# A change to a kernel

A Trainium2 kernel in raw Bass. Each change is traced through the code before it is run; then its result is given, and at the end why.

## The inputs

From the reference program:

~~~python
kernel_name = 'mk_adaln_d1_jaxref_r8_e971c3'
~~~

The reference program's inputs, by name, type and shape:

~~~text
L0_attn_x: float32 [1, 2048, 256]
L0_attn_w_qa: float32 [256, 96]
L0_attn_q_a_norm_w: float32 [96]
L0_attn_w_qb: float32 [96, 3072]
L0_attn_w_kva: float32 [256, 128]
L0_attn_kv_a_norm_w: float32 [64]
L0_attn_w_kvb: float32 [64, 4096]
L0_attn_w_o: float32 [2048, 256]
L0_ffn_w_gate: float32 [256, 8]
L0_ffn_wi_0: float32 [8, 256, 128]
L0_ffn_wi_1: float32 [8, 256, 128]
L0_ffn_wo: float32 [8, 128, 256]
L0_c: float32 [1, 256]
L0_wmod: float32 [256, 1536]
~~~

## The kernel

This version passes the check below. Parts that the changes do not touch are left out, as marked.

~~~python
import math
from contextlib import ExitStack
import numpy as np
import concourse.bass as bass
import concourse.mybir as mybir
F32 = mybir.dt.float32
F32R = mybir.dt.float32r
BF16 = mybir.dt.bfloat16
F16 = mybir.dt.float16
U32 = mybir.dt.uint32
ACT = mybir.ActivationFunctionType
ALU = mybir.AluOpType
AXX = mybir.AxisListType.X
P = 128
S, D = 2048, 256
H, QL, KVL = 16, 96, 64
DN, DR, DV = 128, 64, 128
E, M = 8, 128
NT = S // P
NP = H // 2
KD = D // P
BT = 4
NB = NT // BT
BW = BT * P
SCALE = 1.0 / math.sqrt(DN + DR)
LN_EPS, RMS_EPS = 1e-5, 1e-6
MASKED = -1.0e30
P_SHIFT = 10 * math.log(2.0)
NG = NT // BT
# ... lines 30 to 32 left out
FIRST = []
# ... lines 34 to 37 left out
NC = len(CHUNKS)
FIRST.append(NC)
S_RING, P_RING, PT_RING, MX_RING = 5, 8, 5, 8
# ... lines 41 to 64 left out
def use_of(s):
    turn, at = divmod(s - FIRST[1], NC)
    return turn * NU + USE["t", FIRST[1] + at]
# ... lines 68 to 81 left out
def adaln_block_kernel(nc, x, w_qa, q_norm, w_qb, w_kva, kv_norm, w_kvb, w_o, w_gate, wi_0, wi_1, wo, c, wmod,
                       cos_t, sin_t, cos_k, sin_k, out):
    stack = ExitStack()
    def sb(scope, name, shape, dt=F32):
        return scope.enter_context(nc.sbuf_tensor(name, shape, dt))
    def sem(name):
        return stack.enter_context(nc.semaphore(name))
    with stack:
        bank = [stack.enter_context(nc.psum_tensor(f"bank{n}", [P, BW], F32)) for n in range(8)]
        lat = sb(stack, "lat", [P, NT, H * KVL])
        w_vo = sb(stack, "w_vo", [P, NP, D])
        rowsum = sb(stack, "rowsum", [P, NT, H + 2, 4])
# ... lines 94 to 100 stand in the diff
        kt_a_lo = sb(attn, "kt_a_lo", [P, S], F32R)
        kt_b_hi = sb(attn, "kt_b_hi", [P, S], F32R)
        kt_b_lo = sb(attn, "kt_b_lo", [P, S], F32R)
        ql_hi = sb(attn, "ql_hi", [QL, NG, BT, P], F32R)
        ql_lo = sb(attn, "ql_lo", [QL, NG, BT, P], F32R)
        values = sb(attn, "values", [P, NT, 2 * KVL], F16)
        cos2 = sb(attn, "cos2", [P, S])
# ... lines 108 to 110 left out
        wq_dram = nc.dram_tensor("wq_parts", (2, NP + 1, QL, 3 * P), F32, kind="Internal").ap()
# ... lines 112 to 115 left out
def prepare(nc, sb, sem, k):
    bank, lat, ident, modc, gates, neg_half = k["bank"], k["lat"], k["ident"], k["modc"], k["gates"], k["neg_half"]
    turnstile = k["turnstile"]
    w_vo, wq_dram, values, ident16, mask16 = k["w_vo"], k["wq_dram"], k["values"], k["ident16"], k["mask16"]
    kt = [(k["kt_a_hi"], k["kt_a_lo"]), (k["kt_b_hi"], k["kt_b_lo"]), (k["ql_hi"], k["ql_lo"])]
    with ExitStack() as own:
        flat = lat[:, :, :].rearrange("p t n -> p (t n)")
        ends = np.cumsum([0, H * (DN + DR), H * (DN + DV), H * D, KD * 6 * D, NT * DR, NT * DR]).tolist()
        wqb, wkvb, wov, wm, ck, sk = (flat[:, a:b] for a, b in zip(ends[:-1], ends[1:]))
        wqb = wqb[0:QL].rearrange("p (h n) -> p h n", h=H)
        wkvb = wkvb[0:KVL].rearrange("p (h n) -> p h n", h=H)
        wov = wov.rearrange("p (h n) -> p h n", h=H)
        wm = wm.rearrange("p (k n) -> p k n", k=KD)
        ck = ck.rearrange("p (t n) -> p t n", t=NT)
        sk = sk.rearrange("p (t n) -> p t n", t=NT)
        xs = sb(own, "xs", [P, NT, D])
        wa = sb(own, "wa", [P, KD, QL + KVL + DR])
        qnw = sb(own, "qnw", [QL, 1])
        kvnw = sb(own, "kvnw", [KVL, 1])
        wqb_t = sb(own, "wqb_t", [P, H, QL])
        wk_t = sb(own, "wk_t", [P, H, KVL])
        wv_t = sb(own, "wv_t", [P, H, KVL])
        wq_hi = sb(own, "wq_hi", [QL, NP, 3 * P], F32R)
        wq_lo = sb(own, "wq_lo", [QL, NP, 3 * P], F32R)
# ... lines 140 to 148 stand in the diff
        gate_place, xn_place, ht_place = (w[:, :, :].rearrange("p h n -> p (h n)") for w in (wv_t, wqb_t, wk_t))
        sign = gate_place[:, 0:2 * D].rearrange("p (a n) -> p a n", a=2)
        size = gate_place[:, 2 * D:4 * D].rearrange("p (a n) -> p a n", a=2)
        xn = xn_place[:, 0:BT * D].rearrange("p (t n) -> p t n", t=BT)
        qn = xn_place[:, BT * D:BT * (D + QL)].rearrange("p (t n) -> p t n", t=BT)
        ht = ht_place.rearrange("p (k n) -> p k n", k=KD)
        n_kk = BT * (2 * KVL + DR)
        kk = gate_place[:, 0:n_kk].rearrange("p (t n) -> p t n", t=BT)
        krot = gate_place[:, n_kk:n_kk + BT * DR].rearrange("p (t n) -> p t n", t=BT)
        ld_mod, ld_x, ld_qb, ld_kvb = sem("ld_mod"), sem("ld_x"), sem("ld_qb"), sem("ld_kvb")
        ld_o, ld_a, ld_rope, consts, wq_out = sem("ld_o"), sem("ld_a"), sem("ld_rope"), sem("consts"), sem("wq_out")
        silu_c, crep_ok, mod_mm, mod_ok, gate_ok = (sem(n) for n in ("silu_c", "crep_ok", "mod_mm", "mod_ok", "gate_ok"))
        gate_in, gate_parts, wscaled, wt_mm = sem("gate_in"), sem("gate_parts"), sem("wscaled"), sem("wt_mm")
# ... lines 162 to 169 stand in the diff
                return wqb_t[:, 4 * g:4 * g + 4, :], bank[g][:, :].rearrange("p (h n) -> p h n", h=4)[:, :, 0:QL]
            n = 4 + g if kind == "k" else 6 + g
            to = wk_t if kind == "k" else wv_t
            return to[:, 8 * g:8 * g + 8, :], bank[n][:, :].rearrange("p (h n) -> p h n", h=8)
        even, odd = (wqb.rearrange("p (g two) n -> p g two n", two=2)[:, :, :, DN:].rearrange(
            "p g two (i e) -> p g two i e", e=2)[:, :, :, :, e] for e in range(2))
        def pair_cols(w, at, e):
            return w[:, :, at:at + DR].rearrange("p g (i e) -> p g i e", e=2)[:, :, :, e]
        moves = []
        for at, hd in ((KVL, 0), (P, 1)):
            moves += [(at, 0, even[:, :, hd], 1.0), (at, 1, odd[:, :, hd], 1.0)]
        for at, hd in ((2 * P, 1), (2 * P + DR, 0)):
            moves += [(at, 0, odd[:, :, hd], -1.0), (at, 1, even[:, :, hd], 1.0)]
# ... lines 183 to 189 stand in the diff
                "p (j two n) -> p j two n", two=2, n=KVL)[:, :, hd, :]
        with nc.Block() as block:
            @block.sync
            def _(sp):
                for kd in range(KD):
                    sp.dma_start(ccol[:, kd:kd + 1], k["c"][0, kd * P:kd * P + P].rearrange("(p a) -> p a", a=1)).then_inc(ld_mod, 16)
                sp.dma_start(wm, k["wmod"].rearrange("(k p) n -> p k n", p=P)).then_inc(ld_mod, 16)
                sp.dma_start(qnw[:, :], k["q_norm"].rearrange("(p a) -> p a", a=1)).then_inc(ld_qb, 16)
                sp.dma_start(wqb, k["w_qb"].rearrange("p (h n) -> p h n", h=H)).then_inc(ld_qb, 16)
                sp.dma_start(wa[:, :, 0:QL], k["w_qa"].rearrange("(k p) n -> p k n", p=P)).then_inc(ld_a, 16)
                sp.dma_start(wa[:, :, QL:], k["w_kva"].rearrange("(k p) n -> p k n", p=P)).then_inc(ld_a, 16)
# ... lines 201 to 209 left out
            def _(pool):
                pool.memset(ident[:, :], 0.0).then_inc(consts, 1)
                pool.memset(ident16[:, :], 0.0).then_inc(consts, 1)
                pool.memset(mask16[:, :], 0.0).then_inc(consts, 1)
                pool.memset(neg_half[:, :], -0.5).then_inc(consts, 1)
                pool.wait_ge(consts, 4)
                for m in (ident, ident16):
                    pool.affine_select(out=m[:, :], in_=m[:, :], compare_op=ALU.not_equal, fill=1.0, base=0,
# ... lines 218 to 233 stand in the diff
                    pool.tensor_tensor(out=vb[:, :, KVL:], in0=kk[:, :, 0:KVL], in1=vb[:, :, 0:KVL],
                                       op=ALU.subtract).then_inc(vl_ok, 1)
            @block.scalar
            def _(act):
                act.dma_start(xs[:, :, :], k["x"].rearrange("a (t p) d -> p (a t) d", p=P)).then_inc(ld_x, 16)
                act.dma_start(kvnw[:, :], k["kv_norm"].rearrange("(p a) -> p a", a=1)).then_inc(ld_kvb, 16)
                act.dma_start(wkvb, k["w_kvb"].rearrange("p (h n) -> p h n", h=H)).then_inc(ld_kvb, 16)
                act.dma_start(ck[:, :, :], k["cos_k"].rearrange("(t p) n -> p t n", p=P)).then_inc(ld_rope, 16)
                act.dma_start(sk[:, :, :], k["sin_k"].rearrange("(t p) n -> p t n", p=P)).then_inc(ld_rope, 16)
                for half in range(2):
                    act.dma_start(k["cos2"][half * DR:half * DR + DR, :], k["cos_t"]).then_inc(ld_rope, 16)
                    act.dma_start(k["sin2"][half * DR:half * DR + DR, :], k["sin_t"]).then_inc(ld_rope, 16)
                act.wait_ge(ld_mod, 16 * (KD + 1))
                act.activation(csilu[:, :], ccol[:, :], ACT.Silu).then_inc(silu_c, 1)
                for n, (kind, g) in enumerate(groups):
                    if n % 2 == 0:
                        act.wait_ge(wt_mm, n + 1)
                        to, of = group_out(kind, g)
                        act.activation(to, of, ACT.Copy).then_inc(wt_a, 1)
                act.wait_ge(wscaled, 2)
                for at, e, of, sgn in moves:
                    act.activation(pair_cols(wq_hi, at, e), of, ACT.Copy, scale=sgn).then_inc(wqh_ok, 1)
                for g in range(2):
                    act.wait_ge(abs_mm, g + 1)
                    for hd in range(2):
# ... lines 259 to 280 stand in the diff
                dve.wait_ge(ld_kvb, 32)
                dve.tensor_scalar(wkvb, wkvb, kvnw[:, :], None, ALU.mult).then_inc(wscaled, 1)
                dve.wait_ge(ld_qb, 32)
                dve.tensor_scalar(wqb, wqb, qnw[:, :], SCALE, ALU.mult, ALU.mult).then_inc(wscaled, 1)
                dve.wait_ge(mod_mm, 1)
                dve.tensor_copy(modc[:, :, :], bank[0][:, 0:4 * KD].rearrange("p (j k) -> p j k", k=KD)).then_inc(mod_ok, 1)
                dve.wait_ge(mod_ok, 1)
                odd_rows = modc[:, :, :].rearrange("p (a two) k -> p a two k", two=2)[:, :, 1, :]
                dve.tensor_scalar(odd_rows, odd_rows, 1.0, None, ALU.add).then_inc(mod_ok, 1)
                dve.wait_ge(mod_mm, 2)
                dve.tensor_copy(gates[:, :, :].rearrange("p a n -> p (a n)"), bank[1][:, :]).then_inc(gate_in, 1)
                dve.wait_ge(gate_in, 1)
                dve.tensor_scalar(sign[:, :, :], gates[:, :, :], 0.0, 2.0, ALU.is_ge, ALU.mult).then_inc(gate_parts, 1)
                dve.scalar_tensor_tensor(out=size[:, :, :], in0=gates[:, :, :], scalar=-1.0, in1=gates[:, :, :],
                                         op0=ALU.mult, op1=ALU.max).then_inc(gate_parts, 1)
# ... lines 296 to 298 left out
                dve.scalar_tensor_tensor(out=gates[:, :, :], in0=sign[:, :, :], scalar=-1.0, in1=size[:, :, :],
                                         op0=ALU.add, op1=ALU.mult).then_inc(gate_ok, 1)
                for n, (kind, g) in enumerate(groups):
                    if n % 2 == 1:
                        dve.wait_ge(wt_mm, n + 1)
                        to, of = group_out(kind, g)
                        dve.tensor_copy(to, of).then_inc(wt_v, 1)
                for n, (at, e, of, sgn) in enumerate(moves):
                    dve.wait_ge(wqh_ok, n + 1)
                    hi = pair_cols(wq_hi, at, e).bitcast(F32)
                    dve.scalar_tensor_tensor(out=pair_cols(wq_lo, at, e), in0=of, scalar=sgn, in1=hi, op0=ALU.mult,
                                             op1=ALU.subtract).then_inc(wql_ok, 1)
                for g in range(2):
                    for hd in range(2):
                        dve.wait_ge(wqh_ok, len(moves) + 2 * g + 2)
                        to, of = abs_view(wq_lo, g, hd)
                        hi, _ = abs_view(wq_hi, g, hd)
                        dve.tensor_tensor(out=to, in0=of, in1=hi.bitcast(F32), op=ALU.subtract).then_inc(wql_ok, 1)
                dve.wait_ge(gate_ok, 1)
                for n in range(NP // 2):
# ... lines 319 to 349 stand in the diff
                        swapped = rope.rearrange("p (i e) -> p i e", e=2)
                        to = krot[:, t, :].rearrange("p (i e) -> p i e", e=2)
                        for e in range(2):
                            dve.tensor_tensor(out=to[:, :, e], in0=swapped[:, :, 1 - e], in1=skt[:, :, e],
                                              op=ALU.mult).then_inc(kk_v, 1)
                    for n, (hi, lo) in enumerate(kt):
# ... lines 356 to 361 stand in the diff
                pe.wait_ge(silu_c, 1)
                for j, part in enumerate((0, 1, 3, 4)):
                    for kd in range(KD):
                        at = part * D + kd * P
                        for kk_ in range(KD):
                            last = pe.matmul(bank[0][:, j * KD + kd:j * KD + kd + 1], wm[:, kk_, at:at + P],
                                             csilu[:, kk_:kk_ + 1], start=(kk_ == 0), stop=(kk_ == KD - 1))
                last.then_inc(mod_mm, 1)
                pe.wait_ge(crep_ok, KD)
                for j, part in enumerate((2, 5)):
                    for kk_ in range(KD):
                        last = pe.matmul(bank[1][:, j * D:j * D + D], crep[:, kk_, :], wm[:, kk_, part * D:part * D + D],
# ... lines 374 to 379 left out
                for kind, g in groups:
                    n, step, rows, of = {"q": (g, 4, QL, wqb), "k": (4 + g, 8, KVL, wkvb), "v": (6 + g, 8, KVL, wkvb)}[kind]
                    at = DN if kind == "v" else 0
                    for j in range(step):
                        last = pe.transpose(bank[n][:, j * (BW // step):j * (BW // step) + rows],
                                            of[:, step * g + j, at:at + P], ident[0:rows, 0:rows])
# ... lines 386 to 388 left out
                for g in range(2):
                    for j in range(8):
                        last = pe.matmul(bank[g][0:QL, j * KVL:j * KVL + KVL], wqb_t[:, 8 * g + j, :], wk_t[:, 8 * g + j, :],
                                         start=True, stop=True)
                    last.then_inc(abs_mm, 1)
                pe.wait_ge(ld_o, 16)
                for n in range(NP // 2):
                    for j in range(4):
                        h = 4 * n + j
                        last = pe.matmul(bank[2 + n][(h % 2) * KVL:(h % 2) * KVL + KVL, (j // 2) * D:(j // 2) * D + D],
                                         wv_t[:, h, :], wov[:, h, :], start=True, stop=True)
                    last.then_inc(vo_mm, 1)
# ... lines 401 to 426 stand in the diff
    kt_hi, kt_lo = (k["kt_a_hi"], k["kt_b_hi"]), (k["kt_a_lo"], k["kt_b_lo"])
    ql = (k["ql_hi"], k["ql_lo"])
    BEFORE = len(PREP_READS) + FIRST[1]
    s_bank, t_bank, o_bank = bank[0:S_RING], bank[S_RING:S_RING + 2], bank[S_RING + 2]
    with ExitStack() as own:
        wq = [sb(own, f"wq_pair_{p}", [QL, 3 * P], F32R) for p in ("hi", "lo")]
        q_hi = sb(own, "q_hi", [P, 2, 2, BW], F32R)
# ... lines 434 to 457 left out
        def count(n, turn, per_turn):
            return n if turn is None else turn * per_turn + n
# ... lines 460 to 471 left out
        ROT, PLAIN = (slice(DR, P), slice(0, DR)), (slice(0, DR), slice(DR, P))
        def query_cosine(dve, g, part, use):
            at = slice(g * BW, g * BW + BW)
            if part < 2:
                rot = ROT[part]
                dve.tensor_tensor(out=qf[rot, part, :], in0=bank_of(use)[rot, :], in1=cos2[rot, at],
                                  op=ALU.mult).then_inc(bank_read["v"], 1)
            else:
                dve.tensor_tensor(out=qs[:, :], in0=bank_of(use)[:, :], in1=sin2[:, at], op=ALU.mult).then_inc(bank_read["v"], 1)
        def query_plain(act, part, use):
            act.activation(qf[PLAIN[part], part, :], bank_of(use)[PLAIN[part], :], ACT.Copy).then_inc(bank_read["a"], 1)
        def query_sum(dve, hd):
            dve.tensor_tensor(out=qf[ROT[hd], hd, :], in0=qf[ROT[hd], hd, :], in1=qs[ROT[hd], :], op=ALU.add).then_inc(q_sum, 1)
        def query_high(act, g, hd, n):
            act.wait_ge(q_sum, n * 2 + (hd + 1))
            act.activation(q_hi[:, g % 2, hd, :], qf[:, hd, :], ACT.Copy).then_inc(q_hi_ok, 1)
        def query_low(pool, g, hd, n):
            pool.wait_ge(q_hi_ok, n * 2 + (hd + 1))
            pool.tensor_tensor(out=q_lo[:, g % 2, hd, :], in0=qf[:, hd, :], in1=q_hi[:, g % 2, hd, :].bitcast(F32),
                               op=ALU.subtract).then_inc(q_lo_ok, 1)
        with nc.Block() as block:
            @block.sync
            def _(sp):
                for part in range(2):
                    sp.dma_start(wq[part][:, :].bitcast(F32), wq_dram[part, 0]).then_inc(wq_in, 16)
                with sp.Fori(0, NP) as hp:
                    sp.wait_ge(use_done, hp * NU + (BASE_USES + USE["q", NG - 2, 2] + 1))
                    for part in range(2):
                        sp.dma_start(wq[part][:, :].bitcast(F32),
                                     wq_dram[part, bass.ds(hp + 1, 1)].rearrange("g p n -> (g p) n")).then_inc(wq_in, 16)
                sp.wait_ge(wq_in, 32 * (NP + 1))
            @block.gpsimd
            def _(pool):
# ... lines 505 to 507 left out
                def low_parts(hp, s):
# ... lines 509 to 511 left out
                    pool.tensor_tensor(out=pt_lo[:, s % PT_RING, 0:n], in0=full, in1=cut(full),
                                       op=ALU.subtract).then_inc(low_ok["p"], 1)
# ... lines 514 to 516 left out
                with pool.Fori(0, NP) as hp:
# ... lines 518 to 525 left out
            def _(act):
                act.sem_inc(exp_done, CREDIT)
                act.sem_inc(bank_read["a"], CREDIT)
# ... lines 529 to 534 left out
                def exponentials(hp, s):
# ... lines 536 to 541 left out
                    act.activation(probs[:, s % P_RING, 0:n * P], s_bank[s % S_RING][:, 0:n * P], ACT.Exp,
                                   bias=shift[:, item % MX_RING:item % MX_RING + 1],
                                   accum_out=rowsum[:, i, h, c:c + 1] if hp is None else
                                   rowsum[:, i, bass.ds(hp * 2 + (2 * ahead + h), 1), c]).then_inc(exp_done, 1)
                def evacuate(hp, s):
# ... lines 547 to 549 left out
                    act.activation(pt[:, s % PT_RING, 0:n * P], bank_of(u)[:, 0:n * P], ACT.Copy).then_inc(bank_read["a"], 1)
# ... lines 551 to 563 left out
                with act.Fori(0, NP) as hp:
# ... lines 565 to 576 left out
            def _(dve):
                dve.sem_inc(bank_read["v"], CREDIT)
                dve.sem_inc(sum_read, 1)
# ... lines 580 to 586 left out
                def maximum(hp, item):
                    slot, chunks = item % MX_RING, chunks_of(item)
                    for s in chunks:
                        _, c, n = CHUNKS[s % NC]
                        of = s_bank[s % S_RING][:, 0:n * P]
                        dve.wait_ge(sc_done, count(s + 1, hp, NC))
                        if len(chunks) > 1:
                            dve.tensor_reduce(out=mx[:, slot, c:c + 1], in_=of, axis=AXX, op=ALU.max).then_inc(chunk_max, 1)
                        else:
                            dve.tensor_reduce(out=nmx[:, slot:slot + 1], in_=of, axis=AXX, op=ALU.max,
# ... lines 597 to 603 left out
                    dve.tensor_scalar(shift[:, slot:slot + 1], nmx[:, slot:slot + 1], P_SHIFT, None, ALU.add).then_inc(max_ok, 1)
                def move(hp, item):
                    for s in chunks_of(item):
# ... lines 607 to 612 left out
                        if low_on_vector(s):
                            wait_read(dve, hp, u)
                            dve.tensor_tensor(out=pt_lo[:, s % PT_RING, 0:n * P], in0=full, in1=cut(full),
                                              op=ALU.subtract).then_inc(low_ok["v"], 1)
# ... lines 617 to 620 left out
                with dve.Fori(0, NP) as hp:
                    for r in ROUNDS:
# ... lines 623 to 631 left out
                        dve.tensor_reduce(out=lat[:, i, bass.ds(hp * (2 * KVL) + h * KVL, KVL)],
                                          in_=o_bank[:, 0:2 * KVL].rearrange("p (a n) -> p n a", a=2), axis=AXX,
                                          op=ALU.add).then_inc(sum_read, 1)
# ... lines 635 to 640 left out
            def _(pe):
                pe.sem_inc(use_done, CREDIT)
                pe.sem_inc(pv_done, CREDIT)
# ... lines 644 to 651 left out
                def scores(hp, item):
# ... lines 653 to 658 left out
                    for s in chunks_of(item):
# ... lines 660 to 662 left out
                        at = slice(c * BW, c * BW + cols)
                        keys = [kt_hi[h][:, at], kt_lo[h][:, at]]
# ... lines 665 to 671 left out
                def transpose(hp, s):
                    u, n = use_of(s), CHUNKS[s % NC][2]
                    pe.wait_ge(exp_done, count(CREDIT + s + 1, hp, NC))
                    if not (hp is None and s < 2):
                        wait_read(pe, hp, u - 2)
                    for j in range(n):
                        last = pe.transpose(bank_of(u)[:, j * P:j * P + P], probs[:, s % P_RING, j * P:j * P + P], ident[:, :])
                    last.then_inc(use_done, 1)
                def weigh(hp, s):
# ... lines 681 to 685 left out
                    for j in range(n):
# ... lines 687 to 689 left out
                        pe.matmul(o_bank[:, 0:2 * KVL], high, values[:, key, :], start=(c == 0 and j == 0), stop=False)
                        last = pe.matmul(o_bank[:, 0:KVL], pt_lo[:, s % PT_RING, j * P:j * P + P], values[:, key, 0:KVL],
# ... lines 692 to 697 left out
                with pe.Fori(0, NP) as hp:
# ... lines 699 to 715 left out
def experts(nc, sb, sem, k):
    bank, lat, rowsum, ident, gates = k["bank"], k["lat"], k["rowsum"], k["ident"], k["gates"]
    modc, neg_half, turnstile = k["modc"], k["neg_half"], k["turnstile"]
    up_bank = ((bank[0], bank[1]), (bank[6], bank[7]))
    down_bank, front_bank = bank[2:4], bank[4:6]
    with ExitStack() as own:
        xs = sb(own, "xs_again", [P, NT, D])
# ... lines 723 to 731 left out
        rden = sb(own, "rden", [P, NT, H])
        lat_n = sb(own, "lat_n", [P, 2, H, KVL])
        lat_hi = sb(own, "lat_hi", [P, NP, P], F32R)
        lat_lo = sb(own, "lat_lo", [P, NP, P], F32R)
        stats = sb(own, "stats2", [P, BT, 6])
        mv = sb(own, "mv2", [P, BT, 2])
        rstd = sb(own, "rstd2", [P, BT])
        euler = sb(own, "euler", [P, BT])
        xn = sb(own, "xn2", [P, BT, D])
# ... lines 741 to 744 left out
        stage = [xn[:, :, :].rearrange("p t (a m) -> p (t a) m", m=M), ht[:, :, :].rearrange("p k (a m) -> p (k a) m", m=M),
# ... lines 746 to 786 left out
        with nc.Block() as block:
            @block.sync
            def _(sp):
                sp.dma_start(xs[:, :, :], k["x"].rearrange("a (t p) d -> p (a t) d", p=P)).then_inc(dma["x2_in"], 16)
# ... lines 791 to 799 left out
                with sp.Fori(0, NB) as b:
                    sp.wait_ge(down_read, b * (BT * E) + (BT + BT * E))
                    sp.dma_start(rows[:, bass.ds(b * BT, BT), :], xs[:, bass.ds(b * BT, BT), :]).then_inc(dma["out_ok"], 16)
                sp.wait_ge(dma["out_ok"], 16 * NB)
            @block.gpsimd
            def _(pool):
# ... lines 806 to 809 left out
                def normalise_sums(f, t):
                    pool.wait_ge(flipped, f * (2 * BT) + (2 * t + 2))
                    tile = bass.ds(f * BT + t, 1)
                    pool.tensor_tensor(out=lat_n[:, t % 2], in0=lat[:, tile, :].rearrange("p a (h n) -> p (a h) n", h=H),
                                       in1=rden[:, tile, :].rearrange("p a h -> p (a h)").unsqueeze(2).to_broadcast([P, H, KVL]),
                                       op=ALU.mult).then_inc(latn_ok, 1)
                def turn(f, last):
                    for t in (2, 3):
                        normalise_sums(f, t)
                    pool.wait_ge(var2_ok, f + 1)
                    pool.tensor_tensor(out=rstd[:, :], in0=rstd[:, :], in1=neg_half[:, 0:BT], op=ALU.pow).then_inc(rstd2_ok, 1)
                    if not last:
                        for t in (0, 1):
                            normalise_sums(f + 1, t)
                    pool.wait_ge(gap_ok, f + 1)
                    pool.tensor_tensor(out=ratio[:, :], in0=euler[:, :], in1=gap[:, :], op=ALU.pow).then_inc(ratio_ok, 1)
# ... lines 826 to 830 left out
                with pool.Fori(0, NB - 1) as f:
                    turn(f, False)
                turn(NB - 1, True)
            @block.scalar
            def _(act):
                def flip_high(f, t, first=False):
                    if not (first and t == 0):
                        act.wait_ge(att_mm, f * BT + t)
                    for half in range(2):
                        act.wait_ge(flipped, f * (2 * BT) + (4 + 2 * t + half + 1))
                        act.activation(lat_hi[:, 4 * half:4 * half + 4, :].rearrange("p j n -> p (j n)"),
                                       front_bank[half][:, :], ACT.Copy).then_inc(lath_ok, 1)
                def normed(f):
                    for kd in range(KD):
                        act.wait_ge(xt2_mm, f * KD + (kd + 1))
                        act.activation(ht[:, kd, :], front_bank[kd][:, :], ACT.Identity, scale=modc[:, 3, kd:kd + 1],
                                       bias=modc[:, 2, kd:kd + 1]).then_inc(ht2_ok, 1)
                def normed_high(f):
                    act.wait_ge(ht2_ok, f * KD + KD)
                    for kd in range(KD):
                        act.activation(ht_hi[:, kd, :], ht[:, kd, :], ACT.Copy).then_inc(hth_ok, 1)
# ... lines 852 to 855 left out
                def expert_high(b, e):
                    act.wait_ge(inner_ok, b * E + (2 + e + 1))
                    act.wait_ge(down_mm, b * (BT * E) + BT * (e + 1))
                    act.activation(inner_hi[:, e % 2, :], inner[:, e % 2, :], ACT.Copy).then_inc(inh_ok, 1)
                def turn(b, last):
                    f = b + 1
                    for e in range(E):
                        if e in front_tile and not last:
                            flip_high(f, front_tile[e])
                        if e == E - 2 and not last:
                            act.wait_ge(up_mm, b * E + E)
                            normed_high(f)
                        if e < E - 1:
                            expert_silu(b, e + 1)
                            expert_high(b, e + 1)
                        elif not last:
                            expert_silu(f, 0)
                            expert_high(f, 0)
                        if e == NORM_AT and not last:
                            normed(f)
                act.activation(wvo_hi[:, :, :], w_vo[:, :, :], ACT.Copy).then_inc(w_hi, 1)
                flip_high(0, 0, True)
                for i, (n, kd) in enumerate(pieces):
# ... lines 879 to 881 left out
                    act.activation(wi_hi[n][:, kd], stage[i % len(stage)], ACT.Copy).then_inc(w_hi, 1)
                normed(0)
# ... lines 884 to 887 left out
                act.activation(wo_hi[:, :, :], wo[:, :, :], ACT.Copy).then_inc(w_hi, 1)
                with act.Fori(0, NB - 1) as b:
                    turn(b, False)
                turn(NB - 1, True)
            @block.vector
            def _(dve):
                def flip_low(f, t, first=False):
                    if not (first and t == 0):
                        dve.wait_ge(att_mm, f * BT + t)
                    for half in range(2):
                        dve.wait_ge(lath_ok, f * (2 * BT) + (2 * t + half + 1))
                        hi = lat_hi[:, 4 * half:4 * half + 4, :].rearrange("p j n -> p (j n)")
                        dve.tensor_tensor(out=lat_lo[:, 4 * half:4 * half + 4, :].rearrange("p j n -> p (j n)"),
                                          in0=front_bank[half][:, :], in1=hi.bitcast(F32), op=ALU.subtract).then_inc(latl_ok, 1)
                def add_attention(f, t):
                    tile = xs[:, bass.ds(f * BT + t, 1), :].rearrange("p a d -> p (a d)")
                    dve.wait_ge(att_mm, f * BT + (t + 1))
                    dve.tensor_tensor(out=tile, in0=front_bank[0][:, 0:D], in1=tile, op=ALU.add).then_inc(y_ok, 1)
                    dve.wait_ge(y_ok, f * BT + (t + 1))
                    dve.memset(turnstile[:, :], 0.0)
                    dve.bn_stats(stats[:, t, :], tile).then_inc(st2_ok, 1)
                def normalise(f):
                    dve.wait_ge(st2_ok, f * BT + BT)
                    dve.memset(turnstile[:, :], 0.0)
                    for t in range(BT):
                        dve.bn_aggr(mv[:, t, :], stats[:, t, :]).then_inc(mv2_ok, 1)
                    dve.wait_ge(mv2_ok, f * BT + BT)
                    dve.tensor_scalar(rstd[:, :], mv[:, :, 1], LN_EPS, None, ALU.add).then_inc(var2_ok, 1)
                    dve.wait_ge(rstd2_ok, f + 1)
                    for t in range(BT):
                        tile = xs[:, bass.ds(f * BT + t, 1), :].rearrange("p a d -> p (a d)")
                        dve.tensor_scalar(xn[:, t, :], tile, mv[:, t, 0:1], rstd[:, t:t + 1], ALU.subtract,
                                          ALU.mult).then_inc(xn2_ok, 1)
                def normed_low(f):
                    for kd in range(KD):
                        dve.wait_ge(hth_ok, f * KD + (kd + 1))
                        dve.tensor_tensor(out=ht_lo[:, kd, :], in0=ht[:, kd, :], in1=ht_hi[:, kd, :].bitcast(F32),
                                          op=ALU.subtract).then_inc(htl_ok, 1)
                def choose(f):
# ... lines 927 to 929 left out
                    dve.memset(turnstile[:, :], 0.0)
# ... lines 931 to 933 left out
                    dve.tensor_tensor(out=gap[:, :], in0=top[:, :, 1], in1=top[:, :, 0], op=ALU.subtract).then_inc(gap_ok, 1)
# ... lines 935 to 938 left out
                def weigh(f):
                    dve.wait_ge(ratio_ok, f + 1)
                    dve.tensor_scalar(total[:, :], ratio[:, :], 1.0, None, ALU.add).then_inc(tot_ok, 1)
# ... lines 942 to 944 left out
                    dve.tensor_tensor(out=second_w[:, :], in0=ratio[:, :], in1=first_w[:, :], op=ALU.mult).then_inc(w2_ok, 1)
                    dve.wait_ge(topf_ok, f + 1)
                    dve.wait_ge(w2_ok, f + 1)
                    for t in range(BT):
                        for n, (to, w) in enumerate(((route1, first_w), (route2, second_w))):
                            dve.tensor_scalar(to[:, t, :], placesf[:, :], top_f[:, t, n:n + 1], w[:, t:t + 1], ALU.is_equal,
                                              ALU.mult).then_inc(routes, 1)
                    dve.wait_ge(routes, f * (2 * BT) + 2 * BT)
                    dve.tensor_tensor(out=route[:, :, :], in0=route1[:, :, :], in1=route2[:, :, :], op=ALU.add).then_inc(route_ok, 1)
                    dve.wait_ge(route_ok, f + 1)
                def expert_inner(b, e):
                    dve.wait_ge(silu_ok, b * E + (e + 1))
                    dve.tensor_tensor(out=inner[:, e % 2, :], in0=silu[:, e % 2, :], in1=up_bank[e % 2][1][:, :],
                                      op=ALU.mult).then_inc(inner_ok, 1)
                def expert_low(b, e):
                    dve.wait_ge(inh_ok, b * E + (e + 1))
                    dve.tensor_tensor(out=inner_lo[:, e % 2, :], in0=inner[:, e % 2, :], in1=inner_hi[:, e % 2, :].bitcast(F32),
                                      op=ALU.subtract).then_inc(inl_ok, 1)
                def expert_add(b, e):
                    for t in range(BT):
                        tile = xs[:, bass.ds(b * BT + t, 1), :].rearrange("p a d -> p (a d)")
                        dve.wait_ge(down_mm, b * (BT * E) + (2 * BT + BT * e + t // 2 * 2 + 2))
                        dve.scalar_tensor_tensor(out=tile, in0=down_bank[t // 2][:, (t % 2) * D:(t % 2) * D + D],
                                                 scalar=route[:, t, e:e + 1], in1=tile, op0=ALU.mult,
                                                 op1=ALU.add).then_inc(down_read, 1)
                def turn(b, last):
                    f = b + 1
                    for e in range(E):
                        if e in front_tile and not last:
                            flip_low(f, front_tile[e])
                        if e == NORM_AT and not last:
                            normalise(f)
                        if e == E - 2 and not last:
                            normed_low(f)
                        if e < E - 1:
                            expert_inner(b, e + 1)
                            expert_low(b, e + 1)
                        elif not last:
                            expert_inner(f, 0)
                            expert_low(f, 0)
                        if e in front_tile and not last:
                            add_attention(f, front_tile[e])
                        if e == 0:
                            weigh(b)
                        expert_add(b, e)
                        if e == E - 2 and not last:
                            choose(f)
                dve.sem_inc(inner_ok, 2)
                dve.sem_inc(inl_ok, 2)
                dve.sem_inc(down_read, BT)
                for n, tiles in enumerate((slice(0, BT), slice(BT, NT))):
                    dve.tensor_reduce(out=rden[:, tiles, :], in_=rowsum[:, tiles, 0:H, :], axis=AXX, op=ALU.add).then_inc(den_ok, 1)
# ... lines 997 to 999 left out
                dve.tensor_tensor(out=wvo_lo[:, :, :], in0=w_vo[:, :, :], in1=wvo_hi[:, :, :].bitcast(F32),
                                  op=ALU.subtract).then_inc(w_lo, 1)
# ... lines 1002 to 1004 left out
                for i, (n, kd) in enumerate(pieces):
                    dve.wait_ge(w_hi, 2 + i)
                    dve.tensor_tensor(out=wi_lo[n][:, kd], in0=stage[i % len(stage)], in1=wi_hi[n][:, kd].bitcast(F32),
                                      op=ALU.subtract).then_inc(w_lo, 1)
# ... lines 1009 to 1016 left out
                dve.tensor_tensor(out=wo[:, :, :], in0=wo[:, :, :],
                                  in1=gates[:, 1:2, :].to_broadcast([P, E, D]), op=ALU.mult).then_inc(whole_ok, 1)
# ... lines 1019 to 1021 left out
                dve.tensor_tensor(out=wo_lo[:, :, :], in0=wo[:, :, :], in1=wo_hi[:, :, :].bitcast(F32),
                                  op=ALU.subtract).then_inc(w_lo, 1)
# ... lines 1024 to 1027 left out
            def _(pe):
                def flip(f, t):
                    pe.wait_ge(latn_ok, f * BT + (t + 1))
                    if t > 0:
                        pe.wait_ge(y_ok, f * BT + t)
                    flat = lat_n[:, t % 2].rearrange("p h n -> p (h n)")
                    for half in range(2):
                        for j in range(4):
                            at = (4 * half + j) * P
                            last = pe.transpose(front_bank[half][:, j * P:j * P + P], flat[:, at:at + P], ident[:, :])
                        last.then_inc(flipped, 1)
# ... lines 1039 to 1082 left out
                def turn(b, last):
                    f = b + 1
                    for e in range(E):
                        if e in front_tile and not last:
                            if front_tile[e] == 0:
                                pe.wait_ge(lg_ok, f)
                            flip(f, front_tile[e])
                        if e < E - 1:
                            up(b, e + 1)
                        elif not last:
                            up(f, 0)
                        if e in front_tile and not last:
                            project(f, front_tile[e])
                        if e == NORM_AT + 1 and not last:
                            flip_normed(f)
                        down(b, e)
                        if e == E - 2 and not last:
                            gate(f)
                pe.sem_inc(flipped, 4)
                pe.sem_inc(down_mm, 2 * BT)
# ... lines 1103 to 1138 left out
~~~

## The check

Each version is built for the chip and then run in the instruction-level simulator with its race detector on. The run must end, and the outputs must be finite and agree with the reference within bounds. A version can fail by a data race, a semaphore race, a deadlock, NaN or inf, wrong values, a read of memory that it has not written, or a refusal by the build. The simulator fills memory that was never written with NaN and refuses most reads of bytes that still belong to an earlier tile. The race detector takes semaphore waits and drains, with what follows from them, as order. Queue order serves between TensorE's matmuls and transposes, except in the row-tile case below; on another engine it does not order a compute instruction's write after an earlier compute instruction's read, whatever the distance. It also counts as data races, when nothing orders them, two engines on one PSUM bank and 32-partition quadrant, reads included; two matmuls from different row tiles of one tiling mode into one bank and quadrant; and two Pool instructions in which different Q7 cores both read or both write the same 16 partitions, the cores being counted from each operand's start partition. A wait on an engine's compute instruction covers its earlier compute instructions. Most reads of SBUF or PSUM bytes last written under another tensor's name are refused, padding included.

## Change 1, to the kernel above

~~~diff
--- before.py
+++ after.py
@@ -94,7 +94,7 @@
         ident = sb(stack, "ident", [P, P])
         gates = sb(stack, "gates", [P, 2, D])
         modc = sb(stack, "modc", [P, 4, KD])
-        neg_half = sb(stack, "neg_half", [P, 2 * BT])
+        neg_half = sb(stack, "neg_half", [P, NT])
         turnstile = sb(stack, "turnstile", [P, 1])
         attn = ExitStack()
         kt_a_hi = sb(attn, "kt_a_hi", [P, S], F32R)
@@ -140,9 +140,9 @@
         ccol = sb(own, "ccol", [P, KD])
         csilu = sb(own, "csilu", [P, KD])
         crep = sb(own, "crep", [P, KD, P])
-        stats = sb(own, "stats", [P, BT, 6])
-        mv = sb(own, "mv", [P, BT, 2])
-        rstd = sb(own, "rstd", [P, BT])
+        stats = sb(own, "stats", [P, NT, 6])
+        mv = sb(own, "mv", [P, NT, 2])
+        rstd = sb(own, "rstd", [P, NT])
         junk = sb(own, "junk", [P, BT, QL + KVL])
         ms = sb(own, "ms", [P, BT, 2])
         rms = sb(own, "rms", [P, BT, 2])
@@ -162,8 +162,8 @@
         wt_a, wt_v, abs_mm, wqh_ok, wql_ok = sem("wt_a"), sem("wt_v"), sem("abs_mm"), sem("wqh_ok"), sem("wql_ok")
         vo_mm, vo_ok = sem("vo_mm"), sem("vo_ok")
         st_ok, mv_ok, var_ok, rstd_ok, xn_ok, xt_mm = (sem(n) for n in ("st_ok", "mv_ok", "var_ok", "rstd_ok", "xn_ok", "xt_mm"))
-        ht_ok, a_mm, ms_ok, mse_ok, rms_ok, kk_v, kk_ok, kk_mm, hi_ok, lo_ok, vh_ok, vl_ok = (
-            sem(n) for n in ("ht_ok", "a_mm", "ms_ok", "mse_ok", "rms_ok", "kk_v", "kk_ok", "kk_mm", "hi_ok", "lo_ok", "vh_ok", "vl_ok"))
+        ht_ok, a_mm, ms_ok, mse_ok, rms_ok, kk_v, kk_a, kk_ok, kk_mm, hi_ok, lo_ok, vh_ok, vl_ok = (
+            sem(n) for n in ("ht_ok", "a_mm", "ms_ok", "mse_ok", "rms_ok", "kk_v", "kk_a", "kk_ok", "kk_mm", "hi_ok", "lo_ok", "vh_ok", "vl_ok"))
         groups = [("q", g) for g in range(4)] + [("k", g) for g in range(2)] + [("v", g) for g in range(2)]
         def group_out(kind, g):
             if kind == "q":
@@ -183,7 +183,7 @@
         def block_of(w, n, b):
             return w[:, :, bass.ds(b, 1), :].rearrange("p g a n -> p g (a n)") if n == 2 else w[:, bass.ds(b * BW, BW)]
         def product_of(n):
-            return bank[0][0:QL, :].rearrange("p (g n) -> p g n", n=P) if n == 2 else bank[6 + n][:, :]
+            return bank[6][0:QL, :].rearrange("p (g n) -> p g n", n=P) if n == 2 else bank[6 + n][:, :]
         def abs_view(w, g, hd):
             at = 0 if hd == 0 else P + DR
             return w[:, 4 * g:4 * g + 4, at:at + KVL], bank[g][0:QL, :].rearrange(
@@ -218,16 +218,17 @@
                                        pattern=[[-1, P]], channel_multiplier=1).then_inc(consts, 1)
                 pool.affine_select(out=mask16[:, :], in_=mask16[:, :], compare_op=ALU.is_ge, fill=MASKED, base=0,
                                    pattern=[[-1, P]], channel_multiplier=1).then_inc(consts, 1)
+                pool.wait_ge(var_ok, 1)
+                pool.tensor_tensor(out=rstd[:, :], in0=rstd[:, :], in1=neg_half[:, :], op=ALU.pow).then_inc(rstd_ok, 1)
                 with pool.Fori(0, NB) as b:
-                    pool.wait_ge(var_ok, b + 1)
-                    pool.tensor_tensor(out=rstd[:, :], in0=rstd[:, :], in1=neg_half[:, 0:BT], op=ALU.pow).then_inc(rstd_ok, 1)
                     pool.wait_ge(mse_ok, b + 1)
                     pool.tensor_tensor(out=rms[:, :, :].rearrange("p t n -> p (t n)"),
-                                       in0=rms[:, :, :].rearrange("p t n -> p (t n)"), in1=neg_half[:, :],
+                                       in0=rms[:, :, :].rearrange("p t n -> p (t n)"), in1=neg_half[:, 0:2 * BT],
                                        op=ALU.pow).then_inc(rms_ok, 1)
                     pool.wait_ge(kk_v, b * 12 + 12)
                     pool.tensor_tensor(out=kk[:, :, KVL:KVL + DR], in0=kk[:, :, KVL:KVL + DR], in1=krot[:, :, :],
                                        op=ALU.add).then_inc(kk_ok, 1)
+                    pool.wait_ge(kk_a, b * (3 * BT) + 3 * BT)
                     vb = values[:, bass.ds(b * BT, BT), :]
                     pool.tensor_copy(vb[:, :, 0:KVL], kk[:, :, 0:KVL]).then_inc(vh_ok, 1)
                     pool.wait_ge(vh_ok, b + 1)
@@ -259,22 +260,45 @@
                         to, of = abs_view(wq_hi, g, hd)
                         act.activation(to, of, ACT.Copy).then_inc(wqh_ok, 1)
                 act.wait_ge(mod_ok, 2)
-                with act.Fori(0, NB) as b:
+                def normed(b):
                     for kd in range(KD):
                         act.wait_ge(xt_mm, b * KD + kd + 1)
                         act.activation(ht[:, kd, :], bank[kd][:, :], ACT.Identity, scale=modc[:, 1, kd:kd + 1],
                                        bias=modc[:, 0, kd:kd + 1]).then_inc(ht_ok, 1)
+                def turn(b, last):
                     for t in range(BT):
                         act.wait_ge(a_mm, b * BT + t + 1)
                         of = bank[2 + t][:, :]
                         for n, (a, w) in enumerate(((0, QL), (QL, KVL))):
                             act.activation(junk[:, t, a:a + w], of[:, a:a + w], ACT.Square, scale=1.0 / math.sqrt(w),
                                            accum_out=ms[:, t, n:n + 1]).then_inc(ms_ok, 1)
+                    act.wait_ge(rms_ok, b + 1)
+                    for t in range(BT):
+                        of = bank[2 + t][:, :]
+                        act.activation(qn[:, t, :], of[:, 0:QL], ACT.Copy, scale=rms[:, t, 0:1]).then_inc(kk_a, 1)
+                        for at in (0, KVL + DR):
+                            act.activation(kk[:, t, at:at + KVL], of[:, QL:QL + KVL], ACT.Copy,
+                                           scale=rms[:, t, 1:2]).then_inc(kk_a, 1)
+                    if not last:
+                        normed(b + 1)
                     for n, (hi, _) in enumerate(kt):
                         act.wait_ge(kk_mm, b * 3 + n + 1)
                         act.activation(block_of(hi, n, b), product_of(n), ACT.Copy).then_inc(hi_ok, 1)
+                normed(0)
+                with act.Fori(0, NB - 1) as b:
+                    turn(b, False)
+                turn(NB - 1, True)
             @block.vector
             def _(dve):
+                dve.sem_inc(lo_ok, 3)
+                dve.wait_ge(ld_x, 16)
+                for t in range(NT):
+                    dve.bn_stats(stats[:, t, :], xs[:, t, :]).then_inc(st_ok, 1)
+                dve.wait_ge(st_ok, NT)
+                for t in range(NT):
+                    dve.bn_aggr(mv[:, t, :], stats[:, t, :]).then_inc(mv_ok, 1)
+                dve.wait_ge(mv_ok, NT)
+                dve.tensor_scalar(rstd[:, :], mv[:, :, 1], LN_EPS, None, ALU.add).then_inc(var_ok, 1)
                 dve.wait_ge(silu_c, 1)
                 for kd in range(KD):
                     dve.tensor_copy(crep[:, kd, :], csilu[:, kd:kd + 1].to_broadcast([P, P])).then_inc(crep_ok, 1)
@@ -319,31 +343,21 @@
                     dve.wait_ge(vo_mm, n + 1)
                     dve.tensor_tensor(out=w_vo[:, 2 * n:2 * n + 2, :], in0=bank[2 + n][:, :].rearrange("p (a n) -> p a n", a=2),
                                       in1=gates[:, 0:1, :].to_broadcast([P, 2, D]), op=ALU.mult).then_inc(vo_ok, 1)
-                dve.wait_ge(ld_x, 16)
                 dve.wait_ge(ld_rope, 96)
-                with dve.Fori(0, NB) as b:
-                    xb = xs[:, bass.ds(b * BT, BT), :]
-                    for t in range(BT):
-                        dve.bn_stats(stats[:, t, :], xb[:, t, :]).then_inc(st_ok, 1)
-                    dve.wait_ge(st_ok, b * BT + BT)
-                    dve.memset(turnstile[:, :], 0.0)
-                    for t in range(BT):
-                        dve.bn_aggr(mv[:, t, :], stats[:, t, :]).then_inc(mv_ok, 1)
-                    dve.wait_ge(mv_ok, b * BT + BT)
-                    dve.tensor_scalar(rstd[:, :], mv[:, :, 1], LN_EPS, None, ALU.add).then_inc(var_ok, 1)
-                    dve.wait_ge(rstd_ok, b + 1)
-                    for t in range(BT):
-                        dve.tensor_scalar(xn[:, t, :], xb[:, t, :], mv[:, t, 0:1], rstd[:, t:t + 1], ALU.subtract,
-                                          ALU.mult).then_inc(xn_ok, 1)
+                def normalise(b):
+                    for t in range(BT):
+                        dve.tensor_scalar(xn[:, t, :], xs[:, bass.ds(b * BT + t, 1), :].rearrange("p a d -> p (a d)"),
+                                          mv[:, bass.ds(b * BT + t, 1), 0:1].rearrange("p a n -> p (a n)"),
+                                          rstd[:, bass.ds(b * BT + t, 1)], ALU.subtract, ALU.mult).then_inc(xn_ok, 1)
+                def turn(b, last):
+                    if not last:
+                        dve.wait_ge(xt_mm, b * KD + KD)
+                        dve.memset(turnstile[:, :], 0.0)
+                        normalise(b + 1)
                     dve.wait_ge(ms_ok, b * 2 * BT + 2 * BT)
                     dve.tensor_scalar(rms[:, :, :], ms[:, :, :], RMS_EPS, None, ALU.add).then_inc(mse_ok, 1)
-                    dve.wait_ge(rms_ok, b + 1)
-                    for t in range(BT):
-                        of = bank[2 + t][:, :]
-                        dve.tensor_scalar(qn[:, t, :], of[:, 0:QL], rms[:, t, 0:1], None, ALU.mult)
-                        for at in (0, KVL + DR):
-                            dve.tensor_scalar(kk[:, t, at:at + KVL], of[:, QL:QL + KVL], rms[:, t, 1:2], None, ALU.mult)
-                        rope = of[:, QL + KVL:QL + KVL + DR]
+                    for t in range(BT):
+                        rope = bank[2 + t][:, QL + KVL:QL + KVL + DR]
                         ckt = ck[:, bass.ds(b * BT + t, 1), :].rearrange("p a n -> p (a n)")
                         skt = sk[:, bass.ds(b * BT + t, 1), :].rearrange("p a n -> p (a n)").rearrange("p (i e) -> p i e", e=2)
                         dve.tensor_tensor(out=kk[:, t, KVL:KVL + DR], in0=rope, in1=ckt, op=ALU.mult).then_inc(kk_v, 1)
@@ -356,6 +370,11 @@
                         dve.wait_ge(hi_ok, b * 3 + n + 1)
                         dve.tensor_tensor(out=block_of(lo, n, b), in0=product_of(n), in1=block_of(hi, n, b).bitcast(F32),
                                           op=ALU.subtract).then_inc(lo_ok, 1)
+                dve.wait_ge(rstd_ok, 1)
+                normalise(0)
+                with dve.Fori(0, NB - 1) as b:
+                    turn(b, False)
+                turn(NB - 1, True)
             @block.tensor
             def _(pe):
                 pe.wait_ge(ld_mod, 16 * (KD + 1))
@@ -401,26 +420,36 @@
                 pe.wait_ge(wql_ok, 4 + len(moves))
                 pe.wait_ge(vo_ok, NP // 2)
                 pe.wait_ge(ld_a, 32)
-                with pe.Fori(0, NB) as b:
+                def flip(b):
                     pe.wait_ge(xn_ok, b * BT + BT)
                     for kd in range(KD):
                         for t in range(BT):
                             last = pe.transpose(bank[kd][:, t * P:t * P + P], xn[:, t, kd * P:kd * P + P], ident[:, :])
                         last.then_inc(xt_mm, 1)
+                def turn(b, last_turn):
                     pe.wait_ge(ht_ok, b * KD + KD)
                     for t in range(BT):
                         for kd in range(KD):
                             last = pe.matmul(bank[2 + t][:, 0:QL + KVL + DR], ht[:, kd, t * P:t * P + P], wa[:, kd, :],
                                              start=(kd == 0), stop=(kd == KD - 1))
                         last.then_inc(a_mm, 1)
+                    if not last_turn:
+                        flip(b + 1)
                     pe.wait_ge(kk_ok, b + 1)
+                    pe.wait_ge(kk_a, b * (3 * BT) + 3 * BT)
                     for n, at in enumerate((0, KVL)):
+                        pe.wait_ge(lo_ok, b * 3 + 3)
                         for t in range(BT):
                             last = pe.transpose(bank[6 + n][:, t * P:t * P + P], kk[:, t, at:at + P], ident[:, :])
                         last.then_inc(kk_mm, 1)
-                    for t in range(BT):
-                        last = pe.transpose(bank[0][0:QL, t * P:t * P + P], qn[:, t, :], ident[:, :])
+                    pe.wait_ge(lo_ok, b * 3 + (3 + 1))
+                    for t in range(BT):
+                        last = pe.transpose(bank[6][0:QL, t * P:t * P + P], qn[:, t, :], ident[:, :])
                     last.then_inc(kk_mm, 1)
+                flip(0)
+                with pe.Fori(0, NB - 1) as b:
+                    turn(b, False)
+                turn(NB - 1, True)
 def attend(nc, sb, sem, k):
     bank, lat, rowsum, ident, wq_dram, values = k["bank"], k["lat"], k["rowsum"], k["ident"], k["wq_dram"], k["values"]
     cos2, sin2, ident16, mask16 = k["cos2"], k["sin2"], k["ident16"], k["mask16"]
~~~

### Trace

1. The hunks, in order.
 - Buffers: `neg_half` becomes [P, 16]; `stats`, `mv` and `rstd` cover NT = 16 tiles.
 - Semaphores: `kk_a` is new.
 - `product_of(2)` moves from bank 0 to bank 6.
 - Pool: one `pow` over 16 `rstd` columns before the loop; the rms `pow` takes `neg_half[:, 0:2 * BT]`; a wait on `kk_a` precedes the `values` copy.
 - Scalar: split into `normed` and `turn`. It takes over the writes of `qn` and the two latent parts of `kk`, reading banks 2 to 5 after `rms_ok`. The last turn is peeled.
 - Vector: credit of 3 on `lo_ok`, all statistics first, `normalise(b + 1)` ahead, the `rms_ok` wait and the qn/kk scaling removed, rope products kept on banks 2 to 5.
 - Tensor: `flip(b + 1)` ahead, waits on `kk_a` and `lo_ok`, the qn transpose into bank 6.

2. Statistics. Vector waits `ld_x` 16, issues 16 `bn_stats`, waits `st_ok` 16, issues 16 `bn_aggr`, waits `mv_ok` 16, then writes `rstd` and raises `var_ok` to 1. Pool waits `var_ok` 1 and raises `rstd_ok` to 1 once; both `pow` operands are 16 wide. `neg_half` is filled under `consts`, waited at 4. Vector waits `rstd_ok` 1 before `normalise(0)`. Growth is 288 + 96 + 48 + 32 = 464 bytes a partition. The views `mv[:, bass.ds(..), 0:1]` and `rstd[:, bass.ds(..)]` are [P, 1] fp32 pointer scalars of one dtype, which the Trainium skill's VectorE page allows.

3. Is `xn` overwritten while TensorE reads it? In turn b Vector waits `xt_mm` b*2+2. For b = 0 that is 2, reached when `flip(0)` has ended; for b = 2 it is 6, the end of `flip(2)`. Count 2 cannot come from `flip(1)`, which waits `xn_ok` 8 first. The first `xn` write lands in `wqb_t`, whose last readers are the abs matmuls; Vector has waited `wqh_ok` at `len(moves) + 4`, which Scalar raises after `abs_mm` 2. Ordered.

4. Is bank 0 or 1 overwritten early? `flip(b + 1)` follows TensorE's wait on `ht_ok` b*2+2, raised by both Scalar reads. With the qn product gone from bank 0, no other reader remains there within the loop. Closed by `pe.wait_ge(ht_ok, b * KD + KD)`.

5. Bank 6 is used twice per block. `lo_ok` starts at 3. Block 0: bank 6 and bank 7 fills need 3; the qn fill needs 4, meaning this block's first low part is done, and that one waited `hi_ok` 1, so Scalar's read is done too. Block 1 needs 6 then 7; block 3 needs 12 then 13. Scalar's third high part waits `kk_mm` b*3+3, Vector's third low part waits `hi_ok` b*3+3. Scalar on bank 7 beside Vector on bank 6 is two banks. The reuse is fully ordered, with no cycle: the fourth count needs only the first transposes.

6. Do SBUF overwrites in the next block hold? Scalar ends turn b after `kk_mm` b*3+3, so TensorE has read `qn` and `kk`. Pool's reads of `kk` latent parts for `values` precede its next `rms_ok`, and Scalar waits that count before rewriting `kk`; a wait covers Pool's earlier instructions. Vector's rope writes in block b+1 come after its wait `hi_ok` b*3+3, which goes back through `kk_mm` to `kk_ok` b+1, so Pool's use of `krot` is over. `ms` is rewritten after `rms_ok` b+1, hence after Vector read it. `rms` is rewritten after `hi_ok`, which covers Scalar's scaled copies. All closed.

7. Banks 2 to 5 between the two readers. Before the change one engine, Vector, read both the latent and rope columns after `ms_ok`. Now block 0 runs as follows. Vector waits `ms_ok` 8, writes `rms` and raises `mse_ok` to 1. It then goes straight on to `rope = bank[2 + t][:, QL + KVL:QL + KVL + DR]` and three products per tile, each raising `kk_v`, up to 12. Pool waits `mse_ok` 1, does the `pow`, and raises `rms_ok` to 1; only afterwards does it wait `kk_v` 12. Scalar waits `rms_ok` 1 and reads `bank[2 + t]` for `qn` and `kk`, all 128 partitions.

8. Can anything order Scalar's copies against Vector's rope products? Scalar's only wait is `act.wait_ge(rms_ok, b + 1)`. That reaches back through Pool to `mse_ok`, which is the Vector instruction before the rope products, not after them. In the other direction, the rope products follow `ms_ok` 8, Scalar's squares, and no wait on `kk_a` stands on Vector. The rope products and the scaled copies are therefore concurrent in both directions. Columns differ (0 to 159 against 160 to 223), but the bank and all four quadrants are the same. The Trainium skill's PSUM page says such a pair of reads collides, Scalar read with Vector read on disjoint columns included. The check counts it as a data race. It stands in block 0 and recurs in blocks 1 to 3 (for b = 3, `rms_ok` 4 against `kk_v` 37 to 48).

9. Correctness of the squares against rope: `ms_ok` b*8+8 orders all eight squares before Vector's reads, so that pair is clean. TensorE's next fill of banks 2 to 5 follows `kk_ok` and `kk_a`, both full for the block, so it is clean as well.

10. Progress. Block 0: `xn_ok` 4, `xt_mm` 2, `ht_ok` 2, `a_mm` 4, `ms_ok` 8, `mse_ok` 1, `rms_ok` 1, `kk_a` 12, `kk_ok` 1, `kk_mm`, `hi_ok`, `lo_ok`. Vector's `normalise(1)` needs only `xt_mm` 2, so `flip(1)` cannot block. Scalar's `normed(1)` needs `xt_mm` 4, which TensorE reaches before needing anything further from Scalar. The last turn skips these. No deadlock appears.

11. Weighing: numbers and counts agree and nothing blocks. The fault is the missing order between Scalar's scaled copies and Vector's rope reads of banks 2 to 5, absent from the synchronisation on every schedule and met in the first block. The forecast is a data race by PSUM bank conflict.

Verdict before the run: it fails with a data race (chance of passing: 4 in 100).

### Result

The version failed with a data race.

~~~text
PsumBankConflict: PSUM bank conflict (core 0): Activation READ(bank2) and the earlier DVE READ(bank2) both use PSUM bank 2, partitions 0-31, and nothing orders them: the earlier instruction is DVE instruction #77 and engine Activation is only synchronized with DVE instructions through #74.
Prior Instruction I-493 : DVE TensorTensor out=[dt.float32@wv_t_set+769:[[1024, 128], [2, 32]]] in=[dt.float32@bank2_set+160:[[512, 128], [2, 32]], dt.float32@lat_set:R[DVE_tmp_498][[16384, 128], [2, 32]]] op=AluOpType.mult  update:S[kk_v]++1
Current Instruction I-191 : ACT Activation wait:S[rms_ok]>=R[Activation_tmp_188] out=[dt.float32@wqb_t_set+1024:[[1536, 128], [1, 96]]] in=[dt.float32@bank2_set:[[512, 128], [1, 96]], 0, dt.float32@rms_set:[[8, 128], [1, 1]], 0] func=ActivationFunctionType.Copy  update:S[kk_a]++1
~~~

## Trying a fix

Steps 7 and 8 found it. DVE instruction I-493 is the first rope product, raising `kk_v`; ACT I-191 is the `qn` copy, after `rms_ok` only. Scalar must wait for all twelve products before its copies; they need nothing from those copies, so this direction is free.

~~~diff
--- before.py
+++ after.py
@@ -274,4 +274,5 @@
                                            accum_out=ms[:, t, n:n + 1]).then_inc(ms_ok, 1)
                     act.wait_ge(rms_ok, b + 1)
+                    act.wait_ge(kk_v, b * 12 + 12)
                     for t in range(BT):
                         of = bank[2 + t][:, :]
~~~

Each tile raises `kk_v` three times, so b * 12 + 12 covers the block's four tiles and every Vector read of banks 2 to 5. Vector reaches them with `ms_ok` and no `kk_a`, so no cycle arises; the next block's products follow `hi_ok`, hence this wait. `expert_high` already stacks two register waits. Bank 6 reuse, `lo_ok` and the SBUF reuses recount as ordered; a fault hidden behind the first stop is the remaining risk. Chance of passing: 90 in 100.

The patched version passed the check.

The pass confirms that the named race is gone, with no fault hidden behind it in the check; the patched version was not run on a chip. The patch cures the fault but orders more than needed: the race is per bank, yet tile 0's copies now wait for tile 3's products, an overlap given up. The try calls I-493 the first rope product; `wv_t_set+769` is `krot` at e = 1, tile 0's third.

## Why change 1 failed

The deciding rule, in the check and the Trainium skill's PSUM page alike, is one bank and quadrant for two engines, reads included. Before the change, Vector did both the scaling and the rope reads, so a single engine used the banks at that point. The page measured Scalar read against Vector read at disjoint columns: error 1004 and mostly wrong data where they overlap in time. A chip would therefore be exposed to harm.

The trace in hindsight. The forecast was right. Steps 7 and 8 decided it, and both hold: `rms_ok` reaches back to the Vector instruction ahead of the rope products, and nothing on Scalar waited for `kk_v`. Recounted: 464 bytes of growth, `lo_ok` needs of 3 and 4, then 6 and 7, up to 12 and 13, columns 160 to 223, and `kk_v` 37 to 48 for b = 3. The pass of the patched version, which differs from the failing one by the added wait alone, supports for the check the orders closed in steps 3 to 6 and the progress claim of step 10. No deciding step rested on left-out lines.

To carry over. When part of the access to a PSUM bank moves from one engine to another, list the reads and writes that stay behind and find a wait that orders the two engines wherever they share a bank and a 32-partition quadrant, even for reads of disjoint columns. Of the engine that starts the chain, a wait chained through a third engine covers only the instructions up to the increment that started the chain.
